# A change to a kernel

A Trainium2 kernel in raw Bass. Each change is traced through the code before it is run; then its result is given, and at the end why.

## The inputs

From the reference program:

~~~python
kernel_name = 'mk_conv_attn_hybrid_d2_conv_nchw128_r2_aab419'
~~~

The reference program's inputs, by name, type and shape:

~~~text
x: float32 [4, 64, 32, 32]
L0_conv_W_in_f: float32 [64, 256]
L0_conv_conv_w_f: float32 [128, 2]
L0_conv_conv_b_f: float32 [128]
L0_conv_W_x_f: float32 [128, 40]
L0_conv_W_dt_f: float32 [8, 128]
L0_conv_b_dt_f: float32 [128]
L0_conv_A_log_f: float32 [128, 16]
L0_conv_D_f: float32 [128]
L0_conv_W_out_f: float32 [128, 64]
L0_conv_W_in_b: float32 [64, 256]
L0_conv_conv_w_b: float32 [128, 2]
L0_conv_conv_b_b: float32 [128]
L0_conv_W_x_b: float32 [128, 40]
L0_conv_W_dt_b: float32 [8, 128]
L0_conv_b_dt_b: float32 [128]
L0_conv_A_log_b: float32 [128, 16]
L0_conv_D_b: float32 [128]
L0_conv_W_out_b: float32 [128, 64]
L0_conv_gn_gamma: float32 [64]
L0_conv_gn_beta: float32 [64]
L1_attn_Wq: float32 [64, 64]
L1_attn_Wk: float32 [64, 64]
L1_attn_Wv: float32 [64, 64]
L1_ffn_sigma: float32 [16]
L1_ffn_phi: float32 [2048, 16]
L1_ffn_M_u: float32 [4, 3, 64, 64]
L1_ffn_M_phi_plus: float32 [4, 16, 64, 64]
L1_ffn_M_phi_minus: float32 [4, 16, 64, 64]
L1_ffn_log_weights: float32 [4]
L1_ffn_gumbel: float32 [4]
~~~

## The kernel

This version passes the check below. Parts that the changes do not touch are left out, as marked.

~~~python
from contextlib import ExitStack
import concourse.bass as bass
from concourse import mybir
F32 = mybir.dt.float32
BF16 = mybir.dt.bfloat16
F32R = mybir.dt.float32r
ALU = mybir.AluOpType
ACT = mybir.ActivationFunctionType
AX = mybir.AxisListType
B = 4
C = 64
L = 1024
H = 512
D = 128
N = 16
R = 8
# ... lines 17 to 19 left out
DIRS = "fb"
DEEP = 4
PAIR = 4
DECAYS = 3
Y_LAG = 3
TILES = L // 128
SPANS = TILES // 2
SPAN = 2 * 128
EXPERTS = 4
# ... lines 29 to 36 left out
PARTS = 3
BC = 2 * N
DT_ROW = PARTS * BC
# ... lines 40 to 48 stand in the diff
        return
    engine.wait_ge(semaphore, count)
class Shared:
    pass
def attention_tensors(nc, ctx):
    def sb(name, shape, dt=F32):
        return ctx.enter_context(nc.sbuf_tensor(name, shape, dt))
    a = Shared()
    a.ident = sb("ident", [128, 128])
# ... lines 58 to 72 left out
    a.zeros, a.consts, a.weights_in, a.idents = [ctx.enter_context(nc.semaphore(f"a_{name}")) for name in names.split()]
    return a
def norm_tensors(nc, ctx):
    def sb(name, shape, dt=F32):
        return ctx.enter_context(nc.sbuf_tensor(name, shape, dt))
    g = Shared()
    g.cols = sb("gn_cols", [C, 2])
    g.both = sb("mixed_and_low", [128, L])
    g.mixed = g.both[0:C, :]
# ... lines 82 to 91 left out
def norm_squares(nc, act, g, b, junk, data):
    act.wait_ge(g.mixed_ready, b + 1)
    nc.scalar.activation(junk, data, ACT.Square, scale=GN_COUNT ** -0.5,
                         accum_out=g.sums[:, 1:2]).then_inc(g.squared_ready, 1)
# ... lines 96 to 124 left out
def norm_silu(nc, act, g, b):
    act.wait_ge(g.ready, b + 1)
    nc.scalar.activation(g.mixed[:, :], g.mixed[:, :], ACT.Silu, scale=g.gn[:, 4:5],
                         bias=g.gn[:, 5:6]).then_inc(g.act_ready, 1)
TOKEN_NORM = 5
def center_tokens(nc, dve, semaphore, count, v, cen, sq, small, lo=0, hi=TILES):
# ... lines 131 to 140 left out
def mamba_stage(nc, ins, a, g, e, x1):
    with ExitStack() as ctx:
        def sb(name, shape, dt=F32):
            return ctx.enter_context(nc.sbuf_tensor(name, shape, dt))
        def sem(name):
            return ctx.enter_context(nc.semaphore(name))
        x_pair = sb("x_pair", [2 * C, B, L + 1])
        x_flat = x_pair.rearrange("c b t -> c (b t)")
        packed_in = [sb(f"packed_in_{d}", [2 * C, 3, D]) for d in DIRS]
        w_in, taps, w_gate = ([p[:, j, :] for p in packed_in] for j in range(3))
        w_conv = [sb(f"w_conv_{d}", [2 * C, D]) for d in DIRS]
        packed_inner = [sb(f"packed_inner_{d}", [D, DT_ROW + R + C + N + 2]) for d in DIRS]
        w_x = [p[:, 0:DT_ROW + R] for p in packed_inner]
        w_out = [p[:, DT_ROW + R:DT_ROW + R + C] for p in packed_inner]
        a_log = [p[:, DT_ROW + R + C:DT_ROW + R + C + N] for p in packed_inner]
        cols = [p[:, DT_ROW + R + C + N:] for p in packed_inner]
# ... lines 157 to 163 stand in the diff
        bc_rows = nc.dram_tensor("bc_rows", (2, 2 * N, L), F32, kind="Internal").ap()
# ... lines 165 to 173 stand in the diff
        hidden = [sb(f"hidden_{i}", [D, L]) for i in range(DEEP)]
        b_wide = [sb(f"b_wide_{i}", [D, L]) for i in range(BC_DEEP)]
        c_wide = [sb(f"c_wide_{i}", [D, L]) for i in range(BC_DEEP)]
        drive = [sb(f"drive_{i}", [D, L]) for i in range(2)]
        prod = [sb(f"prod_{i}", [D, L]) for i in range(PAIR)]
        mixed = g.mixed
        xn_t = z_raw[0:C, :]
        cen, sq = (soft[:, j * H:(j + 1) * H].rearrange("p (i c) -> p i c", c=C) for j in range(2))
        xn = a.late[:, H:2 * H].rearrange("p (i c) -> p i c", c=C)
        ps_x = ctx.enter_context(nc.psum_tensor("ps_x", [128, L], F32))
        ps_d = ctx.enter_context(nc.psum_tensor("ps_d", [128, L], F32))
        ps_y = ctx.enter_context(nc.psum_tensor("ps_y", [128, L], F32))
        ps_w = ctx.enter_context(nc.psum_tensor("ps_w", [128, L], F32))
        names = """weights_in x_in z_taken consts w_conv_ready a_ready bc_out
# ... lines 188 to 200 stand in the diff
         ) = [sem(name) for name in names.split()]
        first_in = [sem(f"first_in_{d}") for d in DIRS]
        b_in = [sem(f"b_in_{i}") for i in range(BC_DEEP)]
        c_in = [sem(f"c_in_{i}") for i in range(BC_DEEP)]
        FIRST = 16 * 3, 16
        WEIGHTS = 16 * (2 * 3 + 1)
# ... lines 207 to 219 stand in the diff
            return own_states(last).index(s) % DECAYS
        def decay_freed(u, s, last=False):
            at = own_states(last).index(s) - DECAYS
            if at >= 0:
                return N * u + own_states(last)[at] + 1
            return N * (u - 1) + [p for p in own_states(False) if decay_slot(p) == at + DECAYS][-1] + 1
        def halves(t):
            return [t[:, h * H:(h + 1) * H] for h in range(L // H)]
        with nc.Block() as block:
            @block.sync
            def _(sp):
# ... lines 231 to 254 left out
                def store_rows(u, i):
                    sp.wait_ge(dt_low_ready, u + 1)
                    at_least(sp, prod_ready, N * (u - 1))
                    sp.dma_start(bc_rows[i], dt_low[BC_ROW:BC_ROW + 2 * N, :]).then_inc(bc_out, 16)
                def drive_done(u, s):
                    if s in shared(u == 2 * B - 1):
# ... lines 261 to 279 stand in the diff
                        if s == 12 and u < 2 * B - 1:
                            store_rows(u + 1, 1 - i)
# ... lines 282 to 291 left out
            def _(pool):
                zeros = [x_pair[C:, :, 0:1], x_pair[0:C, :, L:], ident[:, :]]
                for i, part in enumerate(zeros):
                    nc.gpsimd.memset(part, 0.0).then_inc(consts, 1)
# ... lines 296 to 307 left out
                for parity in range(2):
                    nc.gpsimd.affine_select(out=a.mask[:, parity, :, :], in_=a.mask[:, parity, :, :],
                                            compare_op=ALU.is_ge, fill=MASKED, base=parity,
                                            pattern=[[-1, 2], [-2, 128]], channel_multiplier=2).then_inc(a.consts, 1)
                    nc.gpsimd.affine_select(out=a.mask_t[:, parity, :, :], in_=a.mask_t[:, parity, :, :],
                                            compare_op=ALU.is_ge, fill=MASKED, base=-parity,
                                            pattern=[[1, 2], [2, 128]], channel_multiplier=-2).then_inc(a.consts, 1)
                pool.wait_ge(a.consts, 4)
                nc.gpsimd.memset(a.k_one[C:C + 2, :].bitcast(F32), 1.0).then_inc(a.consts, 1)
                pool.wait_ge(a.consts, 5)
                nc.gpsimd.memset(a.q_row[C:, :].bitcast(F32), 0.0).then_inc(a.consts, 1)
                pool.wait_ge(a.consts, 6)
                pool.wait_ge(e.logits_in, 16 * 3)
                nc.gpsimd.tensor_tensor(e.sigma4[:, :], e.sigma[:, :], e.quarter[:, :], ALU.pow).then_inc(e.softmax_ready, 1)
                def residual(b):
# ... lines 323 to 332 stand in the diff
                        for s in range(N):
                            n, k = u * N + s, i * N + s
                            pool.wait_ge(hidden_ready, n + 1)
                            pool.wait_ge(c_in[s % BC_DEEP], 16 * (u * (N // BC_DEEP) + s // BC_DEEP + 1))
                            at_least(pool, prod_summed, n - PAIR + 1)
# ... lines 338 to 346 stand in the diff
                                if i == 1 and s == 8:
                                    residual(b - 1)
# ... lines 349 to 351 left out
                            if i == 1 and last and s == 5:
                                pool.wait_ge(ln_step, TOKEN_NORM)
                                nc.gpsimd.tensor_tensor(a.small[:, 2, :], a.small[:, 1, :], a.minus_half[:, :],
# ... lines 355 to 361 stand in the diff
                batch(B - 1, last=True)
            @block.tensor
            def _(pe):
                def project(i, b, w, done, ps=ps_w):
                    for h, out in enumerate(halves(ps)):
                        mm = nc.tensor.matmul(out, w, x_flat[:, bass.ds(b * (L + 1) + i + h * H, H)], start=True, stop=True)
                    mm.then_inc(done, 1)
# ... lines 369 to 375 stand in the diff
                    scanned(u - 1, WIDE_SHARED[0])
                    project(i, b, w_conv[i][:, :], xp_ready)
# ... lines 378 to 384 stand in the diff
                    for h, out in enumerate(halves(ps_w)):
# ... lines 386 to 416 stand in the diff
                    for h, out in enumerate(halves(ps_y)):
                        for i in range(2):
                            mm = nc.tensor.matmul(out[0:C, :], w_out[i], halves(gated[i])[h],
                                                  start=(i == 0), stop=(i == 1))
                    mm.then_inc(out_ready, 1)
                def batch(b, first=False, last=False):
                    for i in range(2):
                        u = 2 * b + i
                        for s in range(N):
                            n, k = u * N + s, i * N + s
                            v, j, bv = u + 1, 1 - i, (b if i == 0 else b + 1)
                            ahead = not (last and i == 1)
# ... lines 429 to 441 stand in the diff
                                        pe.wait_ge(first_in[1], FIRST[1])
                                        pe.wait_ge(w_conv_ready, 2)
                                    if first and i == 1:
                                        pe.wait_ge(x_in, X_LOADS)
# ... lines 446 to 466 stand in the diff
                                                 x1[:, SPAN * delta + parity:SPAN * (delta + 1):2], ident[0:C, 0:C])
                    mm.then_inc(tok_psum, 1)
                def normed():
                    pe.wait_ge(xn_ready, 1)
                    pe.wait_ge(tok_ready, 1)
                    scanned(2 * B - 1, LAST_SHARE[-1])
                    for t in range(TILES):
                        mm = nc.tensor.transpose(ps_w[0:C, t * 128:(t + 1) * 128], xn[:, t, :], ident[:, :])
# ... lines 475 to 487 left out
                def values():
                    pe.wait_ge(k_ready, 1)
                    for t in range(TILES):
                        mm = nc.tensor.matmul(ps_w[:, t * C:(t + 1) * C], xn_t[:, t * 128:(t + 1) * 128], a.wv[:, :],
# ... lines 492 to 494 left out
                pe.wait_ge(consts, CONSTS)
                pe.wait_ge(first_in[0], FIRST[0])
                pe.wait_ge(w_conv_ready, 1)
                project(0, 0, w_conv[0][:, :], xp_ready)
                pe.wait_ge(weights_in, WEIGHTS)
# ... lines 500 to 508 stand in the diff
                batch(B - 1, last=True)
                for k in range(2 * N - Y_LAG, 2 * N):
                    sum_states(2 * N * (B - 1) + k, k)
# ... lines 512 to 514 left out
            def _(act):
                def take_z(u, i, first=False):
                    act.wait_ge(z_ready, u + 1)
                    if not first:
                        at_least(act, gate_ready, u)
# ... lines 520 to 528 stand in the diff
                    nc.scalar.activation(gate[i][:, :], z_raw[:, :], ACT.Silu).then_inc(gate_ready, 1)
                def norm_take(b):
                    act.wait_ge(out_ready, b + 1)
                    at_least(act, g.x1_ready, b)
                    at_least(act, g.rows_out, 16 * b)
                    nc.scalar.activation(mixed[:, :], ps_y[0:C, :], ACT.Copy, accum_out=g.sums[:, 0:1]).then_inc(g.mixed_ready, 1)
                def take_low(u, i):
# ... lines 536 to 538 left out
                    nc.scalar.activation(dt_low[BC_ROW:DT_ROW + R, :], ps_w[BC_ROW:DT_ROW + R, :],
                                         ACT.Copy).then_inc(dt_low_ready, 1)
                def softplus_exp(u, i, first=False, squared=0):
                    act.wait_ge(dt_psum_ready, u + 1)
                    at_least(act, g.squared_ready, squared)
# ... lines 544 to 550 stand in the diff
                    act.wait_ge(exp_ready, u + 2)
                    at_least(act, minus_one_ready, u - 1)
                    nc.scalar.activation(one_plus[:, :], soft[:, :], ACT.Identity, bias=1.0).then_inc(one_plus_ready, 1)
                    act.wait_ge(one_plus_ready, u + 1)
                    if not first:
                        act.wait_ge(gate_ready, u + 1)
                        nc.scalar.activation(z_raw[:, :], one_plus[:, :], ACT.Copy, bias=-1.0).then_inc(minus_one_ready, 1)
                    at_least(act, hidden_ready, N * (u - 1))
                    at_least(act, dtx_ready, u - 1)
                    nc.scalar.activation(dt[i][:, :], one_plus[:, :], ACT.Ln).then_inc(ln_ready, 1)
                def take_dt(u, i):
                    act.wait_ge(dt_summed, u)
                    nc.scalar.activation(dt[i][:, :], ps_w[:, :], ACT.Copy).then_inc(dt_ready, 1)
                def keep_dtx(u):
# ... lines 565 to 570 stand in the diff
                    nc.scalar.activation(decay[decay_slot(s, last)][:, :], dt[i][:, :], ACT.Exp,
                                         scale=a_neg[i][:, s:s + 1]).then_inc(decay_ready, 1)
                def shared_decay_of(u, i, s, taken, count):
                    act.wait_ge(taken, count)
                    nc.scalar.activation((ps_w if s in WIDE_SHARED else ps_d)[:, :], dt[i][:, :], ACT.Exp,
                                         scale=a_neg[i][:, s:s + 1]).then_inc(share_decay, 1)
                def batch(b, first=False, last=False):
                    for i in range(2):
                        u = 2 * b + i
                        v, j = u + 1, 1 - i
                        final = last and i == 1
                        for s in range(N):
# ... lines 583 to 596 stand in the diff
                                if s == 9:
                                    act.wait_ge(xnt_psum, 1)
                                    nc.scalar.activation(xn_t, ps_w[0:C, :], ACT.Copy).then_inc(xnt_ready, 1)
                                if s == 12:
                                    act.wait_ge(q_psum, 1)
                                    nc.scalar.activation(a.q_parts[:, :], ps_w[:, :], ACT.Copy,
                                                         scale=float(C) ** -0.5).then_inc(q_high_ready, 1)
                                if s == 15:
                                    act.wait_ge(k_psum, 1)
                                    nc.scalar.activation(a.k_high[:, :], ps_w[:, :], ACT.Copy).then_inc(k_high_ready, 1)
                                continue
                            if first and i == 0 and s == 1:
                                act.wait_ge(e.w_step, 2)
                                nc.scalar.activation(e.w[:, 2, :], e.w[:, 0, :], ACT.Exp,
                                                     bias=e.w[:, 1, 0:1]).then_inc(e.softmax_ready, 1)
                            if s == 2:
                                take_z(v, j, first=first and i == 0)
                                shared_decay_of(u, i, POOL_STATES[0], hidden_ready, u * N + POOL_STATES[0])
                                shared_decay_of(u, i, WIDE_SHARED[0], z_taken, v)
                            if s == 3:
                                if first and i == 0:
                                    act.wait_ge(z_kept, 1)
                                    nc.scalar.activation(gate[0][:, :], gate[0][:, :], ACT.Silu).then_inc(gate_ready, 1)
                                silu_gate(v, j)
                                if not first:
                                    if i == 0:
# ... lines 623 to 634 stand in the diff
                            if s == 10:
# ... lines 636 to 639 left out
                            if s == N - 1:
# ... lines 641 to 646 stand in the diff
                nc.scalar.preload_act_table_set("natural_log_exp_and_others")
                take_low(0, 0)
                act.wait_ge(a_log_ready, 2)
# ... lines 650 to 655 left out
                nc.scalar.activation(gate[0][:, :], ps_y[:, :], ACT.Copy).then_inc(z_kept, 1)
# ... lines 657 to 659 left out
                act.wait_ge(drive_ready, 1)
                keep_dtx(0)
# ... lines 662 to 667 stand in the diff
                batch(B - 1, last=True)
                norm_take(B - 1)
            @block.vector
            def _(dve):
                def first_dt():
                    dve.wait_ge(exp_ready, 2)
                    nc.vector.scalar_tensor_tensor(out=z_raw[:, :], in0=ps_w[:, :], scalar=0.0, in1=soft[:, :],
                                                   op0=ALU.max, op1=ALU.add).then_inc(sum_step, 1)
                    dve.wait_ge(one_plus_ready, 1)
                    dve.wait_ge(sum_step, 1)
                    nc.vector.scalar_tensor_tensor(out=z_raw[:, :], in0=one_plus[:, :], scalar=-1.0, in1=z_raw[:, :],
                                                   op0=ALU.add, op1=ALU.subtract).then_inc(sum_step, 1)
                    dve.wait_ge(ln_ready, 1)
# ... lines 681 to 702 stand in the diff
                    order = slice(None) if i == 0 else slice(None, None, -1)
                    if s in shared(final):
                        dve.wait_ge(share_decay, shared_before(u, s, final) + 1)
# ... lines 706 to 713 stand in the diff
                def center_x():
                    dve.wait_ge(tok_ready, 1)
                    center_tokens(nc, dve, ln_step, 0, a.tok, cen, sq, a.small)
                def norm_x():
                    dve.wait_ge(ln_rstd, 1)
                    nc.vector.tensor_tensor(xn, cen, a.small[:, 2, :].unsqueeze(2).to_broadcast([128, TILES, C]),
                                            ALU.mult).then_inc(xn_ready, 1)
                def split_q():
                    dve.wait_ge(q_high_ready, 1)
                    nc.vector.scalar_tensor_tensor(out=a.q_parts[C:, :], in0=ps_w[C:, :], scalar=float(C) ** -0.5,
# ... lines 724 to 732 left out
                def take_values():
                    dve.wait_ge(v_psum, 1)
                    nc.vector.tensor_copy(a.v_one[:, :, 0:C], ps_w[:, 0:H].rearrange("p (i c) -> p i c", i=TILES)
                                          ).then_inc(v_ready, 1)
                first_attention = {4: center_x, 6: norm_x, 13: split_q}
                def batch(b, first=False, last=False):
                    for i in range(2):
                        u = 2 * b + i
                        final = last and i == 1
                        if not (first and i == 0):
                            dve.wait_ge(dtx_kept, u + 1)
# ... lines 744 to 753 stand in the diff
                            if s == N - 2 and not final:
# ... lines 755 to 765 left out
                nc.vector.tensor_tensor(w_conv[0][:, :], w_in[0], taps[0], ALU.mult).then_inc(w_conv_ready, 1)
                dve.wait_ge(consts, CONSTS)
                dve.wait_ge(weights_in, WEIGHTS)
                for i in range(2):
                    nc.vector.tensor_scalar(a_log[i], a_log[i], A_LOG_MAX, None, ALU.min).then_inc(a_log_ready, 1)
                dve.wait_ge(first_in[1], FIRST[1])
                nc.vector.tensor_tensor(w_conv[1][:, :], w_in[1], taps[1], ALU.mult).then_inc(w_conv_ready, 1)
                dve.wait_ge(exp_ready, 1)
# ... lines 774 to 781 stand in the diff
                    batch(b)
# ... lines 783 to 787 left out
def attention_stage(nc, ins, a, g, e, x1, x2, u_all, u_high, u_low):
    with ExitStack() as ctx:
        def sb(name, shape, dt=F32):
            return ctx.enter_context(nc.sbuf_tensor(name, shape, dt))
        def sem(name):
            return ctx.enter_context(nc.semaphore(name))
        ident, small = a.ident, a.small
# ... lines 795 to 840 left out
        def halves(t):
            return [t[:, h * H:(h + 1) * H] for h in range(L // H)]
        with nc.Block() as block:
# ... lines 844 to 884 left out
            def _(pe):
# ... lines 886 to 894 left out
                def normed(b):
                    pe.wait_ge(xn_ready, b)
                    at_least(pe, k_ready, b - 1)
                    for i in range(TILES):
                        h, at = divmod(i * 128, H)
# ... lines 900 to 919 left out
                def scores(b, lo, hi):
# ... lines 921 to 923 left out
                    for c in range(lo, hi):
                        i, at, n = pieces[c]
# ... lines 926 to 972 left out
                def turn_back(b, d, rows, back):
                    half, at = divmod(SPAN * d, H)
# ... lines 975 to 981 left out
                def slot(b):
                    ahead, after = b + 1 < B, b + 2 < B
# ... lines 984 to 1049 left out
            def _(act):
# ... lines 1051 to 1105 left out
                def slot(b):
                    ahead, after = b + 1 < B, b + 2 < B
# ... lines 1108 to 1158 left out
            def _(dve):
# ... lines 1160 to 1210 left out
                def reduce(b, lo, hi):
                    for c in range(lo, hi):
                        i, at, n = pieces[c]
# ... lines 1214 to 1234 left out
                def output(b, d):
# ... lines 1236 to 1239 left out
                    for j in range(2):
                        last = nc.vector.scalar_tensor_tensor(out=x2[:, 2 * d + j, b, :], in0=got[:, j, 0:C],
# ... lines 1242 to 1244 left out
                def slot(b):
                    ahead, after = b + 1 < B, b + 2 < B
# ... lines 1247 to 1308 left out
def weight_tensors(nc, ctx):
    def sb(name, shape, dt=F32):
        return ctx.enter_context(nc.sbuf_tensor(name, shape, dt))
# ... lines 1312 to 1326 left out
def expert_tensors(nc, ctx, e):
    def sb(name, shape, dt=F32):
        return ctx.enter_context(nc.sbuf_tensor(name, shape, dt))
# ... lines 1330 to 1352 left out
        for half in (0, C):
# ... lines 1354 to 1358 left out
    for slot in range(2):
# ... lines 1360 to 1375 left out
def expert_weights(nc, dve, e):
# ... lines 1377 to 1388 left out
    at = 8 + EXPERTS - 1
# ... lines 1390 to 1398 left out
        which, i = divmod(j, EXPERTS)
# ... lines 1400 to 1445 left out
HEAD = 128
# ... lines 1447 to 1451 left out
def turn_tokens(nc, att, u_all, q, banks):
    for i in range(TILES):
        bank, at = divmod(128 * (i // 2), 2 * HEAD)
        mm = nc.tensor.transpose(banks[bank].rearrange("p (a i) -> p a i", a=2)[:, i % 2, at:at + 128],
                                 u_all[:, i, 2 * q:2 * q + 2, :].rearrange("p b c -> p (b c)"), att.ident[:, :])
# ... lines 1457 to 1464 left out
def add_out(nc, dst, w_block, data, first=False):
    return nc.tensor.matmul(dst, w_block, data, start=first, stop=True, skip_group_check=True)
def taps_and_residual(nc, att, e, x2, u_t, q):
# ... lines 1468 to 1470 left out
        add_out(nc, dst, w_block, data, first=bank not in cleared)
        cleared.add(bank)
    for a in range(2):
        for tap in range(AR_TAPS):
            parity = (a + tap) % 2
            back = (tap + parity - a) // 2
            def held(lo, hi):
# ... lines 1478 to 1490 left out
def expert_stage(nc, ins, att, e, x2, u_all, u_high, u_low, out):
# ... lines 1492 to 1497 left out
    with ExitStack() as ctx:
        def sb(name, shape, dt=F32):
            return ctx.enter_context(nc.sbuf_tensor(name, shape, dt))
        def sem(name):
            return ctx.enter_context(nc.semaphore(name))
# ... lines 1503 to 1687 left out
def kernel(**inputs):
# ... lines 1689 to 1695 left out
    for d in DIRS:
        w_in, conv_w, w_x = given[f"W_in_{d}"], given[f"conv_w_{d}"], given[f"W_x_{d}"]
# ... lines 1698 to 1721 left out
~~~

## The check

Each version is built for the chip and then run in the instruction-level simulator with its race detector on. The run must end, and the outputs must be finite and agree with the reference within bounds. A version can fail by a data race, a semaphore race, a deadlock, NaN or inf, wrong values, a read of memory that it has not written, or a refusal by the build. The simulator fills memory that was never written with NaN and refuses most reads of bytes that still belong to an earlier tile.

## Change 1, to the kernel above

~~~diff
--- before.py
+++ after.py
@@ -40,9 +40,11 @@
 BC_ROW = DT_ROW - BC
 BC_DEEP = 4
 POOL_STATES = (2, 3, 6, 9, 15)
+TURNED_STATES = (4, 7, 10)
 WIDE_SHARED = POOL_STATES[1:4]
 DRIVE_OF = {2: 0, 3: 1, 6: 0, 9: 1, 15: 0}
 SHARE = len(POOL_STATES)
+TURNED = len(TURNED_STATES)
 SHARE_AHEAD = 3
 def at_least(engine, semaphore, count):
     if isinstance(count, int) and count <= 0:
@@ -157,7 +159,7 @@
         w_dt = [sb(f"w_dt_{d}", [128, D]) for d in DIRS]
         a_neg = [sb(f"a_neg_{d}", [D, N]) for d in DIRS]
         ident = a.ident
-        xc = [sb(f"xc_{d}", [D, L]) for d in DIRS]
+        xc = sb("xc", [D, L])
         gate = [sb(f"gate_{d}", [D, L]) for d in DIRS]
         dt = [sb(f"dt_{d}", [D, L]) for d in DIRS]
         dtx = sb("dtx", [D, L])
@@ -165,9 +167,10 @@
         gated = [sb(f"gated_{d}", [D, L]) for d in DIRS]
         z_raw = sb("z_raw", [D, L])
         soft = sb("soft", [D, L])
-        rectified = sb("rectified", [D, L])
+        dtx_t = sb("dtx_t", [128, TILES, D])
+        drive_t = sb("drive_t", [128, TILES, D])
+        b_t = sb("b_t", [128, TILES, N])
         minus_ident = sb("minus_ident", [128, 128])
-        skip = [sb(f"skip_{d}", [D, D]) for d in DIRS]
         one_plus = a.late[:, 0:L]
         dt_low = g.both
         decay = [sb(f"decay_{i}", [D, L]) for i in range(DECAYS)]
@@ -188,13 +191,15 @@
             decay_ready drive_ready hidden_ready prod_ready prod_summed xp_ready xc_ready
             z_ready gate_ready xdb_ready dt_low_ready
             dt_psum_ready abs_ready exp_ready ln_ready relu_ready dt_ready dtx_ready dtx_kept gated_ready
-            out_ready a_log_ready one_plus_ready minus_one_ready dt_summed share_ready share_decay diag_ready minus_ready z_kept sum_step tok_psum tok_ready ln_step ln_rstd xn_ready
+            out_ready a_log_ready one_plus_ready minus_one_ready dt_summed share_ready share_decay skip_ready minus_ready z_kept sum_step
+            b_turned b_taken dtx_turned dtx_t_ready drive_t_ready drive_turned tok_psum tok_ready ln_step ln_rstd xn_ready
             xnt_psum xnt_ready q_psum q_high_ready q_ready k_psum k_high_ready k_ready v_psum v_ready"""
         (weights_in, x_in, z_taken, consts, w_conv_ready, a_ready, bc_out,
          decay_ready, drive_ready, hidden_ready, prod_ready, prod_summed, xp_ready, xc_ready,
          z_ready, gate_ready, xdb_ready, dt_low_ready,
          dt_psum_ready, abs_ready, exp_ready, ln_ready, relu_ready, dt_ready, dtx_ready, dtx_kept,
-         gated_ready, out_ready, a_log_ready, one_plus_ready, minus_one_ready, dt_summed, share_ready, share_decay, diag_ready, minus_ready, z_kept, sum_step,
+         gated_ready, out_ready, a_log_ready, one_plus_ready, minus_one_ready, dt_summed, share_ready, share_decay, skip_ready, minus_ready, z_kept, sum_step,
+         b_turned, b_taken, dtx_turned, dtx_t_ready, drive_t_ready, drive_turned,
          tok_psum, tok_ready, ln_step,
          ln_rstd, xn_ready, xnt_psum, xnt_ready, q_psum, q_high_ready, q_ready, k_psum, k_high_ready,
          k_ready, v_psum, v_ready,
@@ -207,13 +212,30 @@
         X_LOADS = 16 * 2
         CONSTS = 7
         AHEAD = 2
-        LAST_SHARE = POOL_STATES[2:3]
+        LAST_SHARE = (2, 6)
+        LAST_TURNED = (7,)
         def shared(last):
             return LAST_SHARE if last else POOL_STATES
+        def turned(last):
+            return LAST_TURNED if last else TURNED_STATES
         def driven_before(u, s, last=False):
+            return (N - SHARE - TURNED) * u + s - sum(p < s for p in shared(last) + turned(last))
+        def decayed_before(u, s, last=False):
             return (N - SHARE) * u + s - sum(p < s for p in shared(last))
         def shared_before(u, s, last=False):
             return SHARE * u + sum(p < s for p in shared(last))
+        def turned_before(u, s, last=False):
+            return TURNED * u + sum(p < s for p in turned(last))
+        def spread_order(last):
+            return [(i, s) for i in range(2) for s in range(N) if s not in turned(last and i == 1)]
+        SLOT_ORDER = (0, 1, 2, 3) * 2 + (0, 1, 2) + (0, 1, 2, 3) * 3 + (0, 1, 2)
+        def b_slot(i, s, last):
+            at = spread_order(last).index((i, s))
+            return SLOT_ORDER[at] if at < len(SLOT_ORDER) else at - len(SLOT_ORDER)
+        def b_loads(b, i, s, last):
+            slot = b_slot(i, s, last)
+            rank = sum(b_slot(j, p, last) == slot for j, p in spread_order(last) if (j, p) < (i, s))
+            return 16 * (b * SLOT_ORDER.count(slot) + rank + 1)
         def own_states(last):
             return [s for s in range(N) if s not in shared(last)]
         def decay_slot(s, last=False):
@@ -261,19 +283,23 @@
                         sp.wait_ge(share_ready, shared_before(u, s, u == 2 * B - 1) + 1)
                     else:
                         sp.wait_ge(drive_ready, driven_before(u, s, u == 2 * B - 1) + 1)
+                held = {}
                 def spread(wide, row, done):
                     sp.dma_start(wide[:, :], bass.AP(bc_rows.tensor, row * L, [[0, 128], [1, L]])).then_inc(done, 16)
                 def spread_b(u, i, s):
-                    if u or s >= BC_DEEP:
-                        drive_done(*divmod(u * N + s - BC_DEEP, N))
-                    spread(b_wide[s % BC_DEEP], i * 2 * N + s, b_in[s % BC_DEEP])
+                    slot = b_slot(i, s, u // 2 == B - 1)
+                    if slot in held:
+                        drive_done(*held[slot])
+                    held[slot] = u, s
+                    spread(b_wide[slot], i * 2 * N + s, b_in[slot])
                 def spread_c(u, i, s):
                     at_least(sp, prod_ready, u * N + s - BC_DEEP + 1)
                     spread(c_wide[s % BC_DEEP], i * 2 * N + N + s, c_in[s % BC_DEEP])
                 def unit(u, i):
                     sp.wait_ge(bc_out, 16 * (u + 1))
                     for s in range(N):
-                        spread_b(u, i, s)
+                        if s not in turned(u == 2 * B - 1):
+                            spread_b(u, i, s)
                         if u or s:
                             before, state = divmod(u * N + s - 1, N)
                             spread_c(before, before % 2, state)
@@ -323,10 +349,11 @@
                     pool.wait_ge(g.act_ready, b + 1)
                     nc.gpsimd.tensor_tensor(x1[:, bass.ds(b * L, L)], mixed[:, :], x_flat[0:C, bass.ds(b * (L + 1), L)],
                                             ALU.add).then_inc(g.x1_ready, 1)
-                def share(u, s):
-                    pool.wait_ge(dtx_kept, u + 1)
-                    pool.wait_ge(b_in[s % BC_DEEP], 16 * (u * (N // BC_DEEP) + s // BC_DEEP + 1))
-                    nc.gpsimd.tensor_tensor(drive[DRIVE_OF[s]][:, :], dtx[:, :], b_wide[s % BC_DEEP][:, :], ALU.mult).then_inc(share_ready, 1)
+                def share(b, i, s, last=False):
+                    slot = b_slot(i, s, last)
+                    pool.wait_ge(dtx_kept, 2 * b + i + 1)
+                    pool.wait_ge(b_in[slot], b_loads(b, i, s, last))
+                    nc.gpsimd.tensor_tensor(drive[DRIVE_OF[s]][:, :], dtx[:, :], b_wide[slot][:, :], ALU.mult).then_inc(share_ready, 1)
                 def batch(b, first=False, last=False):
                     for i in range(2):
                         u = 2 * b + i
@@ -338,9 +365,9 @@
                             nc.gpsimd.tensor_tensor(prod[k % PAIR][:, :], hidden[k % DEEP][:, :],
                                                     c_wide[s % BC_DEEP][:, :], ALU.mult).then_inc(prod_ready, 1)
                             if s + SHARE_AHEAD in shared(last and i == 1):
-                                share(u, s + SHARE_AHEAD)
+                                share(b, i, s + SHARE_AHEAD, last)
                             if s + SHARE_AHEAD - N in shared(last and i == 0) and not (last and i == 1):
-                                share(u + 1, s + SHARE_AHEAD - N)
+                                share(b + i, 1 - i, s + SHARE_AHEAD - N, last)
                             if not first:
                                 if i == 0 and s == 12:
                                     norm_rstd(nc, pool, g, a.minus_half, b - 1)
@@ -355,7 +382,7 @@
                                                         ALU.pow).then_inc(ln_rstd, 1)
                 pool.wait_ge(first_in[0], FIRST[0])
                 pool.wait_ge(x_in, X_LOADS)
-                share(0, POOL_STATES[0])
+                share(0, 0, POOL_STATES[0])
                 batch(0, first=True)
                 with pool.Fori(1, B - 1) as b:
                     batch(b)
@@ -369,7 +396,7 @@
                 def scanned(u, s):
                     pe.wait_ge(hidden_ready, N * u + s + 1)
                 def gate_in(u, i, b):
-                    pe.wait_ge(dtx_ready, u)
+                    pe.wait_ge(dtx_t_ready, 2 * u)
                     project(i, b, w_gate[i], z_ready)
                 def conv_in(u, i, b):
                     pe.wait_ge(z_taken, u)
@@ -378,7 +405,7 @@
                 def low_rank(u, i):
                     pe.wait_ge(xc_ready, u + 1)
                     for h, out in enumerate(halves(ps_w)):
-                        mm = nc.tensor.matmul(out[0:DT_ROW + R, :], w_x[i], halves(xc[i])[h], start=True, stop=True)
+                        mm = nc.tensor.matmul(out[0:DT_ROW + R, :], w_x[i], halves(xc)[h], start=True, stop=True)
                     mm.then_inc(xdb_ready, 1)
                 def dt_in(u, i):
                     pe.wait_ge(dt_low_ready, u + 1)
@@ -386,31 +413,47 @@
                         mm = nc.tensor.matmul(out, w_dt[i][DT_ROW:DT_ROW + R + 1, :],
                                               halves(dt_low)[h][DT_ROW:DT_ROW + R + 1, :], start=True, stop=True)
                     mm.then_inc(dt_psum_ready, 1)
-                def add_part(w, part, start=False, stop=False):
+                def add_part(w, part):
                     for h, out in enumerate(halves(ps_w)):
-                        mm = nc.tensor.matmul(out, w[:, :], halves(part)[h], start=start, stop=stop)
+                        mm = nc.tensor.matmul(out, w[:, :], halves(part)[h], start=False, stop=True, skip_group_check=True)
                     return mm
-                def add_rectified(u):
-                    pe.wait_ge(abs_ready, u + 1)
+                def add_exponential(u):
                     pe.wait_ge(relu_ready, u)
-                    add_part(ident, rectified, start=True)
-                def add_exponential(u):
                     pe.wait_ge(exp_ready, u + 2)
                     add_part(ident, soft)
                 def add_logarithm(u, i):
                     pe.wait_ge(minus_one_ready, u)
                     add_part(minus_ident, z_raw)
                     pe.wait_ge(ln_ready, u + 1)
-                    add_part(ident, dt[i], stop=True).then_inc(dt_summed, 1)
-                def skip_in(u, i):
-                    at_least(pe, gated_ready, u)
+                    add_part(ident, dt[i]).then_inc(dt_summed, 1)
+                def turn_dtx(u):
+                    pe.wait_ge(dtx_ready, u + 1)
+                    pe.wait_ge(consts, CONSTS)
+                    for t in range(TILES):
+                        mm = nc.tensor.transpose(ps_w[:, t * C:(t + 1) * C], dt_low[BC_ROW:, t * 128:(t + 1) * 128],
+                                                 ident[BC_ROW:, BC_ROW:])
+                    mm.then_inc(b_turned, 1)
+                    pe.wait_ge(dtx_kept, u + 1)
+                    for half in (1, 0):
+                        if half == 0:
+                            pe.wait_ge(b_taken, u + 1)
+                        for t in range(half * SPANS, (half + 1) * SPANS):
+                            mm = nc.tensor.transpose(ps_w[:, t * 128:(t + 1) * 128], dtx[:, t * 128:(t + 1) * 128], ident[:, :])
+                        mm.then_inc(dtx_turned, 1)
+                def turn_drive(u, s, last=False):
+                    scanned(u, s - 2)
+                    for half in range(2):
+                        pe.wait_ge(drive_t_ready, 2 * turned_before(u, s, last) + half + 1)
+                        for t in range(half * SPANS, (half + 1) * SPANS):
+                            mm = nc.tensor.transpose(ps_d[:, t * 128:(t + 1) * 128], drive_t[:, t, :], ident[:, :])
+                    mm.then_inc(drive_turned, 1)
+                def sum_states(n, k, seeded=None):
+                    pe.wait_ge(prod_ready, n + 1)
+                    if seeded is not None:
+                        pe.wait_ge(skip_ready, seeded + 1)
                     for h, out in enumerate(halves(ps_y)):
-                        nc.tensor.matmul(out, skip[i][:, :], halves(xc[i])[h], start=True, stop=False)
-                def sum_states(n, k):
-                    pe.wait_ge(prod_ready, n + 1)
-                    for h, out in enumerate(halves(ps_y)):
-                        mm = nc.tensor.matmul(out, ident[:, :], halves(prod[k % PAIR])[h], start=False,
-                                              stop=(k % N == N - 1))
+                        mm = nc.tensor.matmul(out, ident[:, :], halves(prod[k % PAIR])[h], start=False, stop=True,
+                                              skip_group_check=True)
                     mm.then_inc(prod_summed, 1)
                 def out_product(b):
                     pe.wait_ge(gated_ready, 2 * b + 2)
@@ -429,13 +472,16 @@
                             if s == Y_LAG:
                                 if i == 0 and not first:
                                     out_product(b - 1)
+                                if Y_LAG + 1 in turned(not ahead):
+                                    turn_drive(u, Y_LAG + 1, not ahead)
+                                if i == 0 and not first:
                                     conv_in(v, j, bv)
-                                    pe.wait_ge(g.mixed_ready, b)
-                                skip_in(u, i)
                             if s == 13 and ahead:
                                 add_logarithm(v, j)
                             if not (first and k < Y_LAG):
-                                sum_states(n - Y_LAG, (k - Y_LAG) % (2 * N))
+                                sum_states(n - Y_LAG, (k - Y_LAG) % (2 * N), u if s == Y_LAG else None)
+                            if s > Y_LAG and s + 1 in turned(not ahead):
+                                turn_drive(u, s + 1, not ahead)
                             if ahead:
                                 if s == 2:
                                     if first and i == 0:
@@ -446,21 +492,21 @@
                                     gate_in(v, j, bv)
                                 if s == Y_LAG and (i == 1 or first):
                                     conv_in(v, j, bv)
-                                if s == (7 if i == 1 or first else 5):
+                                if s == (7 if i == 1 or first else 6):
                                     scanned(u, WIDE_SHARED[1])
                                     low_rank(v, j)
                                 if s == 10:
                                     scanned(u, WIDE_SHARED[2])
                                     dt_in(v, j)
-                                if s == 11:
-                                    add_rectified(v)
                                 if s == 12:
                                     add_exponential(v)
+                                if s == N - 1:
+                                    turn_dtx(v)
                             elif s in first_attention:
                                 first_attention[s]()
                 def tokens():
                     pe.wait_ge(g.squared_ready, B - 1)
-                    pe.wait_ge(dtx_ready, 2 * B)
+                    pe.wait_ge(dtx_t_ready, 2 * 2 * B)
                     for t in range(TILES):
                         delta, parity = divmod(t, 2)
                         mm = nc.tensor.transpose(ps_w[:, t * C:(t + 1) * C],
@@ -500,9 +546,8 @@
                 low_rank(0, 0)
                 dt_in(0, 0)
                 project(0, 0, w_gate[0], z_ready, ps=ps_y)
-                pe.wait_ge(diag_ready, 2)
                 pe.wait_ge(minus_ready, 1)
-                pe.wait_ge(z_kept, 1)
+                turn_dtx(0)
                 batch(0, first=True)
                 with pe.Fori(1, B - 1) as b:
                     batch(b)
@@ -520,9 +565,11 @@
                     nc.scalar.activation(z_raw[:, :], ps_w[:, :], ACT.Copy).then_inc(z_taken, 1)
                 def silu_input(u, i):
                     act.wait_ge(xp_ready, u + 1)
-                    at_least(act, dtx_ready, u - 1)
-                    at_least(act, prod_summed, N * (u - 2) + 1)
-                    nc.scalar.activation(xc[i][:, :], ps_w[:, :], ACT.Silu, bias=cols[i][:, 0:1]).then_inc(xc_ready, 1)
+                    at_least(act, dtx_ready, u)
+                    nc.scalar.activation(xc[:, :], ps_w[:, :], ACT.Silu, bias=cols[i][:, 0:1]).then_inc(xc_ready, 1)
+                def skip_in(u, i):
+                    at_least(act, gated_ready, u)
+                    nc.scalar.activation(ps_y[:, :], xc[:, :], ACT.Copy, scale=cols[i][:, 1:2]).then_inc(skip_ready, 1)
                 def silu_gate(u, i):
                     act.wait_ge(z_taken, u)
                     at_least(act, gated_ready, u - 1)
@@ -544,7 +591,7 @@
                     at_least(act, dt_summed, u - 1)
                     nc.scalar.activation(soft[:, :], ps_w[:, :], ACT.Abs).then_inc(abs_ready, 1)
                     if not first:
-                        nc.scalar.activation(rectified[:, :], ps_w[:, :], ACT.Relu).then_inc(relu_ready, 1)
+                        nc.scalar.activation(ps_w[:, :], ps_w[:, :], ACT.Relu).then_inc(relu_ready, 1)
                     act.wait_ge(abs_ready, u + 1)
                     nc.scalar.activation(soft[:, :], soft[:, :], ACT.Exp, scale=-1.0).then_inc(exp_ready, 1)
                 def softplus_ln(u, i, first=False):
@@ -565,6 +612,22 @@
                     act.wait_ge(dtx_ready, u + 1)
                     at_least(act, share_ready, SHARE * u)
                     nc.scalar.activation(dtx[:, :], ps_x[:, :], ACT.Copy).then_inc(dtx_kept, 1)
+                def take_turned(u):
+                    act.wait_ge(b_turned, u + 1)
+                    nc.scalar.activation(b_t[:, :, :], ps_w[:, 0:H].rearrange("p (t c) -> p t c", c=C)[:, :, 0:N],
+                                         ACT.Copy).then_inc(b_taken, 1)
+                    for n, half in enumerate((1, 0)):
+                        act.wait_ge(dtx_turned, 2 * u + n + 1)
+                        nc.scalar.activation(dtx_t[:, half * SPANS:(half + 1) * SPANS, :].rearrange("p t d -> p (t d)"),
+                                             ps_w[:, half * H:(half + 1) * H], ACT.Copy).then_inc(dtx_t_ready, 1)
+                def scale_drive(u, s, last=False):
+                    act.wait_ge(b_taken, u + 1)
+                    act.wait_ge(dtx_t_ready, 2 * u + 2)
+                    at_least(act, drive_turned, turned_before(u, s, last))
+                    for t in range(TILES):
+                        part = nc.scalar.activation(drive_t[:, t, :], dtx_t[:, t, :], ACT.Copy, scale=b_t[:, t, s:s + 1])
+                        if t % SPANS == SPANS - 1:
+                            part.then_inc(drive_t_ready, 1)
                 def decay_of(u, i, s, last=False):
                     act.wait_ge(dt_ready, u + 1)
                     at_least(act, hidden_ready, decay_freed(u, s, last))
@@ -583,14 +646,19 @@
                             t = s + AHEAD
                             if t < N and t not in shared(final):
                                 decay_of(u, i, t, final)
+                            if t in turned(final) and t != TURNED_STATES[0]:
+                                scale_drive(u, t, final)
                             if t == N and not final:
                                 decay_of(v, j, 0, last and i == 0)
                             if final:
+                                if s == 2:
+                                    shared_decay_of(u, i, LAST_SHARE[0], hidden_ready, u * N + LAST_SHARE[0])
                                 if s == 3:
+                                    skip_in(u, i)
                                     act.wait_ge(tok_psum, 1)
                                     nc.scalar.activation(a.tok[:, :, :].rearrange("p i c -> p (i c)"), ps_w[:, 0:H],
                                                          ACT.Copy).then_inc(tok_ready, 1)
-                                    shared_decay_of(u, i, LAST_SHARE[0], tok_ready, 1)
+                                    shared_decay_of(u, i, LAST_SHARE[1], tok_ready, 1)
                                 if s == 6:
                                     norm_silu(nc, act, g, b - 1)
                                     nc.scalar.preload_act_table_set("natural_log_exp_and_others")
@@ -623,12 +691,13 @@
                                         norm_take(b - 1)
                                     else:
                                         norm_silu(nc, act, g, b - 1)
+                                skip_in(u, i)
                                 silu_input(v, j)
                                 nc.scalar.preload_act_table_set("natural_log_exp_and_others")
                             if s == 4:
                                 shared_decay_of(u, i, WIDE_SHARED[1], xc_ready, v + 1)
                             if s == 6 and i == 0 and not first:
-                                norm_squares(nc, act, g, b - 1, rectified[0:C, :], mixed[:, :])
+                                norm_squares(nc, act, g, b - 1, soft[0:C, :], mixed[:, :])
                             if s == 7:
                                 take_low(v, j)
                                 shared_decay_of(u, i, WIDE_SHARED[2], dt_low_ready, v + 1)
@@ -641,6 +710,9 @@
                                 shared_decay_of(u, i, POOL_STATES[4], hidden_ready, u * N + POOL_STATES[4])
                                 keep_dtx(v)
                                 decay_of(v, j, 1, last and i == 0)
+                                take_turned(v)
+                                if TURNED_STATES[0] in turned(last and i == 0):
+                                    scale_drive(v, TURNED_STATES[0], last and i == 0)
                 nc.scalar.preload_act_table_set("silu_and_others")
                 act.wait_ge(weights_in, WEIGHTS)
                 silu_input(0, 0)
@@ -662,6 +734,8 @@
                 act.wait_ge(consts, CONSTS)
                 nc.scalar.activation(a.ident_r[:, :], ident[:, :], ACT.Copy).then_inc(a.idents, 1)
                 nc.scalar.activation(a.ident_bf[:, :], ident[:, :], ACT.Copy).then_inc(a.idents, 1)
+                take_turned(0)
+                scale_drive(0, TURNED_STATES[0])
                 batch(0, first=True)
                 with act.Fori(1, B - 1) as b:
                     batch(b)
@@ -681,22 +755,23 @@
                     dve.wait_ge(sum_step, 2)
                     nc.vector.tensor_tensor(dt[0][:, :], dt[0][:, :], z_raw[:, :], ALU.subtract).then_inc(dt_ready, 1)
                     dve.wait_ge(dt_ready, 1)
-                    nc.vector.tensor_tensor(ps_x[:, :], dt[0][:, :], xc[0][:, :], ALU.mult).then_inc(dtx_ready, 1)
+                    nc.vector.tensor_tensor(ps_x[:, :], dt[0][:, :], xc[:, :], ALU.mult).then_inc(dtx_ready, 1)
                     dve.wait_ge(dtx_ready, 1)
                 def dt_x(u, i):
                     dve.wait_ge(dt_ready, u + 1)
                     dve.wait_ge(dtx_kept, u)
                     dve.wait_ge(drive_ready, driven_before(u - 1, N - 2) + 1)
-                    nc.vector.tensor_tensor(ps_x[:, :], ps_w[:, :], xc[i][:, :], ALU.mult).then_inc(dtx_ready, 1)
+                    nc.vector.tensor_tensor(ps_x[:, :], ps_w[:, :], xc[:, :], ALU.mult).then_inc(dtx_ready, 1)
                 def gate_of(u, i, b):
                     dve.wait_ge(prod_summed, N * (u + 1))
                     dve.wait_ge(gate_ready, u + 1)
                     at_least(dve, out_ready, b if i == 0 else b - 1)
                     nc.vector.tensor_tensor(gated[i][:, :], ps_y[:, :], gate[i][:, :], ALU.mult).then_inc(gated_ready, 1)
-                def drive_step(u, s, final):
-                    at_least(dve, hidden_ready, u * N + s - (s - 1 in shared(final) and s - 1 in WIDE_SHARED))
-                    dve.wait_ge(b_in[s % BC_DEEP], 16 * (u * (N // BC_DEEP) + s // BC_DEEP + 1))
-                    nc.vector.tensor_tensor(ps_d[:, :], ps_x[:, :], b_wide[s % BC_DEEP][:, :], ALU.mult).then_inc(drive_ready, 1)
+                def drive_step(b, i, s, last):
+                    slot = b_slot(i, s, last)
+                    at_least(dve, hidden_ready, (2 * b + i) * N + s)
+                    dve.wait_ge(b_in[slot], b_loads(b, i, s, last))
+                    nc.vector.tensor_tensor(ps_d[:, :], ps_x[:, :], b_wide[slot][:, :], ALU.mult).then_inc(drive_ready, 1)
                 def scan_step(u, i, s, final):
                     n, k = u * N + s, i * N + s
                     at_least(dve, prod_ready, n - DEEP + 1)
@@ -706,8 +781,11 @@
                         dve.wait_ge(share_ready, shared_before(u, s, final) + 1)
                         left, right = (ps_w if s in WIDE_SHARED else ps_d), drive[DRIVE_OF[s]]
                     else:
-                        dve.wait_ge(decay_ready, driven_before(u, s, final) + 1)
-                        dve.wait_ge(drive_ready, driven_before(u, s, final) + 1)
+                        dve.wait_ge(decay_ready, decayed_before(u, s, final) + 1)
+                        if s in turned(final):
+                            dve.wait_ge(drive_turned, turned_before(u, s, final) + 1)
+                        else:
+                            dve.wait_ge(drive_ready, driven_before(u, s, final) + 1)
                         left, right = decay[decay_slot(s, final)], ps_d
                     nc.vector.tensor_tensor_scan(hidden[k % DEEP][:, order], left[:, order], right[:, order], 0.0, ALU.mult,
                                                  ALU.add).then_inc(hidden_ready, 1)
@@ -744,10 +822,8 @@
                         for s in range(N):
                             if first and i == 0 and s == 1:
                                 dve.wait_ge(dtx_kept, 1)
-                            if s in shared(final) and s in WIDE_SHARED:
-                                drive_step(u, s + 1, final)
-                            elif s not in shared(final) and not (s - 1 in shared(final) and s - 1 in WIDE_SHARED):
-                                drive_step(u, s, final)
+                            if s not in shared(final) + turned(final):
+                                drive_step(b, i, s, last)
                             scan_step(u, i, s, final)
                             if s == 1 and not (first and i == 0):
                                 gate_of(u - 1, 1 - i, b)
@@ -774,8 +850,6 @@
                 for i in range(2):
                     nc.vector.tensor_scalar(a_neg[i][:, :], a_neg[i][:, :], -1.0, None, ALU.mult).then_inc(a_ready, 1)
                 nc.vector.tensor_scalar(minus_ident[:, :], ident[:, :], -1.0, None, ALU.mult).then_inc(minus_ready, 1)
-                for i in range(2):
-                    nc.vector.tensor_scalar(skip[i][:, :], ident[:, :], cols[i][:, 1:2], None, ALU.mult).then_inc(diag_ready, 1)
                 first_dt()
                 batch(0, first=True)
                 with dve.Fori(1, B - 1) as b:
~~~

### Trace

1. The diff, in order.
- Constants: `TURNED_STATES = (4, 7, 10)`, `TURNED = 3`.
- SBUF: one `xc` instead of two. `rectified` and `skip` are gone; `dtx_t`, `drive_t`, `b_t` are new.
- Semaphores: `skip_ready` replaces `diag_ready`; `b_turned`, `b_taken`, `dtx_turned`, `dtx_t_ready`, `drive_t_ready`, `drive_turned` are added.
- Counting: `LAST_SHARE = (2, 6)`, `LAST_TURNED = (7,)`, new `driven_before`, `decayed_before`, `turned_before`, `b_slot`, `b_loads`.
- SP: `spread_b` by slot, turned states skipped.
- Pool: `share(b, i, s, last)`.
- PE: `turn_dtx`, `turn_drive`, no `add_rectified`, no PE skip product, all of `sum_states` with `start=False`.
- ACT: `skip_in` into `ps_y`, Relu in place in `ps_w`, `take_turned`, `scale_drive`, junk output in `soft`.
- DVE: drives only for states neither shared nor turned, and a scan wait on `drive_turned`.

2. Space per partition. Freed: 4096 (`xc`) + 4096 (`rectified`) + 1024 (`skip`) = 9216 B. Added: 4096 + 4096 + 512 = 8704 B. The total shrinks.

3. Does `sum_states` accumulate on the skip term that ACT wrote? The Trainium skill's PSUM page says ScalarE writes leave the written bits alone, and a matmul without the first flag adds where the bit is set. `project(0, 0, w_gate[0], z_ready, ps=ps_y)` writes 128 partitions × 512 columns of both banks with `start=True`, so every bit is set. `out_product` clears quadrants 0 and 1 and sets all 512 columns of each bank again. The bits are therefore set at every seed. In `ps_w`, `dt_in` sets all bits; Relu keeps them, and `add_part` adds. The narrower transposes that leave some bits clear come before the next `dt_in`.

4. Order on `ps_y`. `skip_in(u)` waits `gated_ready >= u`, so `gate_of(u-1)` has read. With i=0 it follows `norm_take(b-1)`, which waited `out_ready >= b`. PE at s=3 waits `skip_ready >= u+1` before state 0's sum. Unit 0 has `act.wait_ge(z_kept, 1)` earlier on ACT. Unit 7 has `skip_in` in its `final` branch. No cross-engine gap.

5. Same-engine write after read on ACT: `norm_take` reads `ps_y` and `skip_in` writes it; Abs reads `ps_w` and Relu overwrites it; `skip_in` reads `xc` and `silu_input` writes it. In the last case with i=0 after the first batch, `conv_in` precedes the sum that waits `skip_ready`, so no transitive wait helps. The Trainium skill calls ScalarE's queue strict FIFO; its measured same-engine hazards are reads after writes. Back-to-back ACTIVATEs overlap a little, but a later one streams its output behind the earlier one's input. Whether the detector accepts this is not settled by the printed lines; it remains the open risk.

6. Single `xc`: `silu_input(v)` waits `dtx_ready >= v`, so DVE's `dt_x(v-1)` has read it. PE's `low_rank(v-1)` lies earlier in the same chain.

7. `turn_dtx(v)` at PE s=15. It waits `dtx_ready >= v+1`, so DVE has finished with `ps_w`. Eight [128,64] transposes fill bank 0. Half 1 of `dtx` fills bank 1, and half 0 enters bank 0 only after `b_taken`. ACT copies half 1 after count 2v+1 and half 0 after 2v+2. `gate_in` for the next unit waits for both copies through `dtx_t_ready >= 2u`. `BC_ROW` is 96-32 = 64, so both transpose operands start at partition 64 and hold 64 rows; columns 0 to 15 are B. Rows 105 to 127 of `dt_low` are filled, if at all, in left-out lines, though the added `consts` wait fits a fill there. `keep_dtx(v+1)` and `take_low(v+1)` follow `take_turned(v)` on ACT, so `dtx` and `dt_low` are not overwritten early.

8. `turn_drive` into `ps_d`. It waits for the scan of s-2: states 2, 5, 8. Is state s-1 still reading `ps_d`? States 3, 6, 9 are all in `WIDE_SHARED` and scan from `ps_w` and `drive`. In unit 7 only state 7 is turned and 6 is shared. `drive_step` for 5, 8, 11 waits until the turned scan is over. The ACT decays for 2 and 15 wait on their own hidden counts. No bank collision.

9. Counts. Unit u, states 4, 7, 10: `drive_t_ready` goes 6u+2, +4, +6; `drive_turned` 3u+1, +2, +3. Unit 7: before state 7 they are 42 and 21; PE waits 43 and 44, and DVE waits 22. DVE drives 0, 1, 5, 8, 11, 12, 13, 14 number eight, equal to 16-5-3. Decays stay at 11 per unit, which `decayed_before` keeps. Shares reach 35 before unit 7, whose state 2 waits 36. `tokens` waits 2·2·4 = 16 copies, two from each of eight units.

10. B slots. A batch has 26 loads, and `SLOT_ORDER` has 8+3+12+3 = 26, with 7, 7, 7, 5 per slot. The last batch has 28; positions 26 and 27 take slots 0 and 1. Its i=0 half maps as in other batches, so `share(b + 1, 0, ...)` with `last=False` is right for B-1 too. `held` remembers only loaded states, so `drive_done` waits for the real previous reader. Each slot has one load in flight.

11. Cycles. PE s=3: `turn_drive(u, 4)` needs state 2 and ACT's scale from the previous unit's s=15. ACT s=5 needs `drive_turned` 3u+1, met at PE s=3; ACT s=8 needs 3u+2, met at PE s=6. The low-rank product moved to s=6 stands after `turn_drive(u, 7)` and waits for scan 6, whose decay ACT issued at s=4. At s=15 the sum of state 12 precedes `turn_dtx`, so Pool can go on to state 0 of v. For `share(15)`, slot 1 at index 12 waits for drive 12, which needs products only to 8. No loop closes.

12. Soft as junk at s=6: `add_exponential` read `soft` earlier, and ACT's `take_dt` waited `dt_summed` after it. `softplus_exp` waits `squared_ready` before Abs.

13. Removed waits: `z_kept` and `diag_ready` on PE are covered by `skip_ready` and `consts`; `mixed_ready` by ACT program order. The [128,1] scales are ordinary ScalarE operands, and `cols` follows ACT's `weights_in` wait.

14. No cross-engine fault was found. The riskiest new access is the seeded `ps_y`, closed by `pe.wait_ge(skip_ready, seeded + 1)` and the earlier `start=True` writes. What remains is the detector's view of the ACT reuse in step 5 and the hidden fill of `dt_low`. The forecast is a pass.

Verdict before the run: it passes the check (chance of passing: 66 in 100).

### Result

The version failed with a data race.

~~~text
RaceCondition: Single-core race (core 0)
WRITE(ps_y) without proper synchronization with prior op READ(ps_y) which is Activation instruction #146, but this WRITE is only synchronized with Activation instructions through #141.
Prior Instruction I-2568 : ACT Activation wait:S[gn_rows_out]>=R[Activation_tmp_2565] out=[dt.float32@mixed_and_low_set:[[1024, 64], [1, 1024]], dt.float32@gn_sums_set:[[2, 64], [1, 1]]] in=[dt.float32@ps_y_set:[[1024, 64], [1, 1024]], 0, 1, 0] func=ActivationFunctionType.Copy  update:S[gn_mixed_ready]++1
Current Instruction I-2570 : ACT Activation wait:S[gated_ready]>=R[Activation_tmp_2527] out=[dt.float32@ps_y_set:[[1024, 128], [1, 1024]]] in=[dt.float32@xc_set:[[1024, 128], [1, 1024]], 0, dt.float32@packed_inner_f_set+185:[[186, 128], [1, 1]], 0] func=ActivationFunctionType.Copy  update:S[skip_ready]++1
~~~

## Trying a fix

Step 5's open risk: `norm_take` is #146, I-2568, reading `ps_y`; `skip_in` is I-2570, overwriting it while synchronized only through #141. The repair supplies `mixed_ready` at count b, and own-engine waits for step 5's two other pairs, Abs before Relu and `skip_in` before `silu_input`.

~~~diff
--- before.py
+++ after.py
@@ -567,4 +567,5 @@
                     act.wait_ge(xp_ready, u + 1)
                     at_least(act, dtx_ready, u)
+                    at_least(act, skip_ready, u)
                     nc.scalar.activation(xc[:, :], ps_w[:, :], ACT.Silu, bias=cols[i][:, 0:1]).then_inc(xc_ready, 1)
                 def skip_in(u, i):
@@ -591,7 +592,7 @@
                     at_least(act, dt_summed, u - 1)
                     nc.scalar.activation(soft[:, :], ps_w[:, :], ACT.Abs).then_inc(abs_ready, 1)
+                    act.wait_ge(abs_ready, u + 1)
                     if not first:
                         nc.scalar.activation(ps_w[:, :], ps_w[:, :], ACT.Relu).then_inc(relu_ready, 1)
-                    act.wait_ge(abs_ready, u + 1)
                     nc.scalar.activation(soft[:, :], soft[:, :], ACT.Exp, scale=-1.0).then_inc(exp_ready, 1)
                 def softplus_ln(u, i, first=False):
@@ -690,4 +691,5 @@
                                     if i == 0:
                                         norm_take(b - 1)
+                                        act.wait_ge(g.mixed_ready, b)
                                     else:
                                         norm_silu(nc, act, g, b - 1)
~~~

`norm_take(b - 1)` raises `mixed_ready` to b, `skip_in(u - 1)` raises `skip_ready` to u, and Abs raises `abs_ready` to u + 1. Each wait names an instruction already issued on ACT, so no cycle appears and no space is added. The remaining risk is a second fault that the first hid, such as the fill of `dt_low` rows read by `turn_dtx`, or wrong values in the seeded sums. A pass is more likely than not. Chance of passing: 77 in 100.

The patched version stopped with an error in the simulator.

~~~text
RuntimeError: Attempt to update semaphore #200 result_ready_0 but uncleared and last updated by c_in_3
~~~

### A second try, on top of the first

The first try's cause held: its fault is gone, and another that it hid shows. `result_ready_0`, not printed here and likely of a later stage, got #200, whose last update came from `c_in_3` and was never cleared. `c_in_3` is the last semaphore `mamba_stage` makes, hence the first its `ExitStack` gives back; likely the allocator wrapped. Change 1 swaps `diag_ready` for `skip_ready` and adds six: `b_turned` to `drive_turned`. A repair can give six back. PE's three can share `dtx_turned`, six counts a unit, and ACT's three `dtx_t_ready`, nine a unit. `minus_ready` is implied by `dtx_ready`, a later update on DVE, and `relu_ready` by `exp_ready`, a later one on ACT. That leaves the original number without touching stages not printed.

~~~diff
--- before.py
+++ after.py
@@ -191,14 +191,14 @@
             decay_ready drive_ready hidden_ready prod_ready prod_summed xp_ready xc_ready
             z_ready gate_ready xdb_ready dt_low_ready
-            dt_psum_ready abs_ready exp_ready ln_ready relu_ready dt_ready dtx_ready dtx_kept gated_ready
-            out_ready a_log_ready one_plus_ready minus_one_ready dt_summed share_ready share_decay skip_ready minus_ready z_kept sum_step
-            b_turned b_taken dtx_turned dtx_t_ready drive_t_ready drive_turned tok_psum tok_ready ln_step ln_rstd xn_ready
+            dt_psum_ready abs_ready exp_ready ln_ready dt_ready dtx_ready dtx_kept gated_ready
+            out_ready a_log_ready one_plus_ready minus_one_ready dt_summed share_ready share_decay skip_ready z_kept sum_step
+            dtx_turned dtx_t_ready tok_psum tok_ready ln_step ln_rstd xn_ready
             xnt_psum xnt_ready q_psum q_high_ready q_ready k_psum k_high_ready k_ready v_psum v_ready"""
         (weights_in, x_in, z_taken, consts, w_conv_ready, a_ready, bc_out,
          decay_ready, drive_ready, hidden_ready, prod_ready, prod_summed, xp_ready, xc_ready,
          z_ready, gate_ready, xdb_ready, dt_low_ready,
-         dt_psum_ready, abs_ready, exp_ready, ln_ready, relu_ready, dt_ready, dtx_ready, dtx_kept,
-         gated_ready, out_ready, a_log_ready, one_plus_ready, minus_one_ready, dt_summed, share_ready, share_decay, skip_ready, minus_ready, z_kept, sum_step,
-         b_turned, b_taken, dtx_turned, dtx_t_ready, drive_t_ready, drive_turned,
+         dt_psum_ready, abs_ready, exp_ready, ln_ready, dt_ready, dtx_ready, dtx_kept,
+         gated_ready, out_ready, a_log_ready, one_plus_ready, minus_one_ready, dt_summed, share_ready, share_decay, skip_ready, z_kept, sum_step,
+         dtx_turned, dtx_t_ready,
          tok_psum, tok_ready, ln_step,
          ln_rstd, xn_ready, xnt_psum, xnt_ready, q_psum, q_high_ready, q_ready, k_psum, k_high_ready,
@@ -227,4 +227,12 @@
         def turned_before(u, s, last=False):
             return TURNED * u + sum(p < s for p in turned(last))
+        def turns(u, n):
+            return (3 + TURNED) * u + n
+        def copies(u, n):
+            return (3 + 2 * TURNED) * u + n
+        def drives_turned(u, s, last=False):
+            return 3 * (u + 1) + turned_before(u, s, last)
+        def drives_scaled(u, s, last=False):
+            return 3 * (u + 1) + 2 * turned_before(u, s, last)
         def spread_order(last):
             return [(i, s) for i in range(2) for s in range(N) if s not in turned(last and i == 1)]
@@ -397,5 +405,5 @@
                     pe.wait_ge(hidden_ready, N * u + s + 1)
                 def gate_in(u, i, b):
-                    pe.wait_ge(dtx_t_ready, 2 * u)
+                    pe.wait_ge(dtx_t_ready, copies(u - 1, 3))
                     project(i, b, w_gate[i], z_ready)
                 def conv_in(u, i, b):
@@ -419,5 +427,4 @@
                     return mm
                 def add_exponential(u):
-                    pe.wait_ge(relu_ready, u)
                     pe.wait_ge(exp_ready, u + 2)
                     add_part(ident, soft)
@@ -433,9 +440,9 @@
                         mm = nc.tensor.transpose(ps_w[:, t * C:(t + 1) * C], dt_low[BC_ROW:, t * 128:(t + 1) * 128],
                                                  ident[BC_ROW:, BC_ROW:])
-                    mm.then_inc(b_turned, 1)
+                    mm.then_inc(dtx_turned, 1)
                     pe.wait_ge(dtx_kept, u + 1)
                     for half in (1, 0):
                         if half == 0:
-                            pe.wait_ge(b_taken, u + 1)
+                            pe.wait_ge(dtx_t_ready, copies(u, 1))
                         for t in range(half * SPANS, (half + 1) * SPANS):
                             mm = nc.tensor.transpose(ps_w[:, t * 128:(t + 1) * 128], dtx[:, t * 128:(t + 1) * 128], ident[:, :])
@@ -444,8 +451,8 @@
                     scanned(u, s - 2)
                     for half in range(2):
-                        pe.wait_ge(drive_t_ready, 2 * turned_before(u, s, last) + half + 1)
+                        pe.wait_ge(dtx_t_ready, drives_scaled(u, s, last) + half + 1)
                         for t in range(half * SPANS, (half + 1) * SPANS):
                             mm = nc.tensor.transpose(ps_d[:, t * 128:(t + 1) * 128], drive_t[:, t, :], ident[:, :])
-                    mm.then_inc(drive_turned, 1)
+                    mm.then_inc(dtx_turned, 1)
                 def sum_states(n, k, seeded=None):
                     pe.wait_ge(prod_ready, n + 1)
@@ -507,5 +514,5 @@
                 def tokens():
                     pe.wait_ge(g.squared_ready, B - 1)
-                    pe.wait_ge(dtx_t_ready, 2 * 2 * B)
+                    pe.wait_ge(dtx_t_ready, copies(2 * B - 1, 3))
                     for t in range(TILES):
                         delta, parity = divmod(t, 2)
@@ -547,5 +554,4 @@
                 dt_in(0, 0)
                 project(0, 0, w_gate[0], z_ready, ps=ps_y)
-                pe.wait_ge(minus_ready, 1)
                 turn_dtx(0)
                 batch(0, first=True)
@@ -594,5 +600,5 @@
                     act.wait_ge(abs_ready, u + 1)
                     if not first:
-                        nc.scalar.activation(ps_w[:, :], ps_w[:, :], ACT.Relu).then_inc(relu_ready, 1)
+                        nc.scalar.activation(ps_w[:, :], ps_w[:, :], ACT.Relu)
                     nc.scalar.activation(soft[:, :], soft[:, :], ACT.Exp, scale=-1.0).then_inc(exp_ready, 1)
                 def softplus_ln(u, i, first=False):
@@ -615,19 +621,18 @@
                     nc.scalar.activation(dtx[:, :], ps_x[:, :], ACT.Copy).then_inc(dtx_kept, 1)
                 def take_turned(u):
-                    act.wait_ge(b_turned, u + 1)
+                    act.wait_ge(dtx_turned, turns(u, 1))
                     nc.scalar.activation(b_t[:, :, :], ps_w[:, 0:H].rearrange("p (t c) -> p t c", c=C)[:, :, 0:N],
-                                         ACT.Copy).then_inc(b_taken, 1)
+                                         ACT.Copy).then_inc(dtx_t_ready, 1)
                     for n, half in enumerate((1, 0)):
-                        act.wait_ge(dtx_turned, 2 * u + n + 1)
+                        act.wait_ge(dtx_turned, turns(u, n + 2))
                         nc.scalar.activation(dtx_t[:, half * SPANS:(half + 1) * SPANS, :].rearrange("p t d -> p (t d)"),
                                              ps_w[:, half * H:(half + 1) * H], ACT.Copy).then_inc(dtx_t_ready, 1)
                 def scale_drive(u, s, last=False):
-                    act.wait_ge(b_taken, u + 1)
-                    act.wait_ge(dtx_t_ready, 2 * u + 2)
-                    at_least(act, drive_turned, turned_before(u, s, last))
+                    act.wait_ge(dtx_t_ready, copies(u, 3))
+                    act.wait_ge(dtx_turned, drives_turned(u, s, last))
                     for t in range(TILES):
                         part = nc.scalar.activation(drive_t[:, t, :], dtx_t[:, t, :], ACT.Copy, scale=b_t[:, t, s:s + 1])
                         if t % SPANS == SPANS - 1:
-                            part.then_inc(drive_t_ready, 1)
+                            part.then_inc(dtx_t_ready, 1)
                 def decay_of(u, i, s, last=False):
                     act.wait_ge(dt_ready, u + 1)
@@ -786,5 +791,5 @@
                         dve.wait_ge(decay_ready, decayed_before(u, s, final) + 1)
                         if s in turned(final):
-                            dve.wait_ge(drive_turned, turned_before(u, s, final) + 1)
+                            dve.wait_ge(dtx_turned, drives_turned(u, s, final) + 1)
                         else:
                             dve.wait_ge(drive_ready, driven_before(u, s, final) + 1)
@@ -852,5 +857,5 @@
                 for i in range(2):
                     nc.vector.tensor_scalar(a_neg[i][:, :], a_neg[i][:, :], -1.0, None, ALU.mult).then_inc(a_ready, 1)
-                nc.vector.tensor_scalar(minus_ident[:, :], ident[:, :], -1.0, None, ALU.mult).then_inc(minus_ready, 1)
+                nc.vector.tensor_scalar(minus_ident[:, :], ident[:, :], -1.0, None, ALU.mult)
                 first_dt()
                 batch(0, first=True)
~~~

Six semaphores go, so the stage makes as many as in the passing kernel and #200 should not be handed out twice. In unit 7, ACT's copies end at 66 and its drive at 68; PE's drive brings `dtx_turned` to 46, which DVE awaits. Each merged semaphore has one updating engine. The risks are a left-out use of a removed name and a fault in code that the simulator had not reached. A pass stays likelier than not. Chance of passing: 77 in 100.

The patched version passed the check.

The run confirms the read-write order on `ps_y` and clears the semaphore reuse; it was not made on a chip. The patch cures both, and Relu now waits for Abs to complete. For i = 1 the `skip_ready` wait repeats order from PE. "six counts a unit" and "nine a unit" fail for unit 7: four and five. That all six semaphores had to go is not shown, nor is any hunk alone; the allocator's wrap was a guess marked likely.

## Why change 1 failed

The deciding rule comes from the check's message: an ACT write has to be ordered after an earlier ACT read of the same bytes by a wait or an explicit drain, not by program order. In the passing kernel PE wrote the skip term, behind `pe.wait_ge(g.mixed_ready, b)`; the change moved the writer to ACT and dropped that wait.

The Trainium skill calls the ScalarE queue strict FIFO, says back-to-back ACTIVATEs overlap by about 93 ns, and measures same-engine hazards only for reads after writes. Whether a chip is harmed is therefore unclear, and not run.

The second fault has its own rule: semaphores are a counted resource. A NeuronCore has 256, and the simulator refuses an update by a new owner of a number that was not cleared. With as many semaphores in the stage as before the change, the refusal was gone. How the numbers are handed out, and where `result_ready_0` is made, stand in no printed line, so the link from the count to the reuse is an inference that the passing run supports.

The trace in hindsight. Step 5 named the exact pair and then left it as an open risk. Its claim that the later write "streams its output behind the earlier one's input" does not replace a completion count. Step 13 was false: it replaced the removed `mixed_ready` wait "by ACT program order", which the detector does not accept as the end of the read. Step 14 was false too: it called the seeded `ps_y` "closed" by the `skip_ready` wait and the `start=True` writes, but neither orders the ACT write after the ACT read. The wait lists showed it: nothing before the write implies `g.mixed_ready >= b`.

Step 6 checked the `xc` readers on DVE and PE but not `skip_in`; step 5 had named that read and rightly found no transitive wait for i = 0 after the first batch, yet left it open. For i = 0 after the first batch, `conv_in` precedes PE's `skip_ready` wait, so `silu_input` could overwrite `xc` with no order after that read. For i = 1, `conv_in` comes after that wait.

Step 5's second pair, Abs then in-place Relu on `ps_w`, has its wait in the patched version, but no run reported it.

Step 1 listed the added semaphores and step 2 totalled SBUF bytes, but no step totalled semaphores. That total would have pointed to the second fault, which stayed hidden until the race was gone.

To carry over. When an ACTIVATE overwrites bytes that an earlier ACTIVATE reads, require a wait or an explicit drain covering that read, whether or not the change removed a wait; this check does not count program order as the replacement. Total the semaphores a change adds as well as its bytes.
